# A change to a kernel

A Trainium2 kernel in raw Bass. Each change is traced through the code before it is run; then its result is given, and at the end why.

## The inputs

From the reference program:

~~~python
kernel_name = 'mk_decoder_postln_d1_seqx_r8_51a411'
~~~

The reference program's inputs, by name, type and shape:

~~~text
x: float32 [4, 256, 256]
ctx_512: float32 [4, 256, 64]
L0_attn_Wq: float32 [256, 256]
L0_attn_Wk: float32 [256, 64]
L0_attn_Wv: float32 [256, 64]
L0_attn_Wo: float32 [256, 256]
L0_xattn_W0: float32 [8, 64, 32]
L0_xattn_a_self0: float32 [8, 32]
L0_xattn_a_neigh0: float32 [8, 32]
L0_xattn_b0: float32 [8, 32]
L0_xattn_W1: float32 [8, 256, 32]
L0_xattn_a_self1: float32 [8, 32]
L0_xattn_a_neigh1: float32 [8, 32]
L0_xattn_b1: float32 [8, 32]
L0_ffn_gate_w: float32 [256, 8]
L0_ffn_gate_b: float32 [8]
L0_ffn_w1: float32 [8, 256, 1024]
L0_ffn_b1: float32 [8, 1024]
L0_ffn_w2: float32 [8, 1024, 256]
L0_ffn_b2: float32 [8, 256]
~~~

## The kernel

This version passes the check below. Parts that the changes do not touch are left out, as marked.

~~~python
from contextlib import ExitStack
import concourse.bass as bass
from concourse import mybir
F32 = mybir.dt.float32
BF16 = mybir.dt.bfloat16
F16 = mybir.dt.float16
U32 = mybir.dt.uint32
I32 = mybir.dt.int32
ALU = mybir.AluOpType
ACT = mybir.ActivationFunctionType
AX = mybir.AxisListType
P = 128
B, S, D = 4, 256, 256
N = B * S
T = N // P
H, HKV, DK = 32, 8, 8
G = H // HKV
GH, GO, FIN = 8, 32, 64
E, F = 8, 1024
SCALE = float(DK) ** -0.5
MASK_VAL = -10000000000.0
EPS = 1e-5
Q_PART = (0, 0, 0, 1, 1, 2)
K_PART = (0, 1, 2, 0, 1, 0)
DATA_ROWS = 8 * len(Q_PART)
MAX_ROWS = 2
SLOTS = 3
SLOT_ROWS = N + P
TILES = 2 * N // P + E - 1
UP = 64.0
ROW = D + 2
LAYERS = ((0, 0), (1, 0), (0, 1), (1, 1), (2, 0), (3, 0), (2, 1), (3, 1))
UNITS = 8 * len(LAYERS)
STEPS = UNITS + 9
RING = 5
def spread(b, first, per, skip=0):
    return {(b, j // SLOTS, j % SLOTS): first + (j - skip) // per for j in range(skip, HKV * SLOTS)}
S_STEP = {**spread(2, 5, 3), **spread(3, 23, 4)}
# ... lines 39 to 49 stand in the diff
def bc(ap, axis, n):
    a = ap.unsqueeze(axis)
    shape = list(a.shape)
    shape[axis] = n
    return a.to_broadcast(shape)
def bank_uses():
# ... lines 56 to 61 stand in the diff
        if k % 8 == 0 and 1 <= nxt - 1 < len(LAYERS):
            uses.append(("feat", nxt - 1))
        if k % 8 == 5:
            if nxt < len(LAYERS):
# ... lines 66 to 73 stand in the diff
    with ExitStack() as ctx:
        def sb(name, shape, dt=F32):
            return ctx.enter_context(nc.sbuf_tensor(name, shape, dt))
        def sem(name):
            return ctx.enter_context(nc.semaphore(name))
        ps = ctx.enter_context(nc.psum_tensor("ps", [P, 8, 512], F32))
        SB, EB, PB, OB, MB = (0, 1), (2, 3), (4, 5), 6, 7
        PROJ = (4, 2)
        w1 = sb("w1", [P, E, 2, F])
        w2 = sb("w2", [P, E, 8, D])
        work = sb("work", [P, 10752])
        def carver(area):
            at = [0]
            def carve(shape, dt=F32):
                size = 1
                for n in shape[1:]:
                    size *= n
                words = size if dt in (F32, U32, I32) else size // 2
                ap = area[0:shape[0], at[0]:at[0] + words]
                at[0] += words
                assert at[0] <= area.shape[1], (at[0], shape)
                if dt is not F32:
                    ap = ap.bitcast(dt)
                names = "abcdef"[:len(shape) - 1]
                if len(shape) == 2:
                    return ap
                return ap.rearrange("p (" + " ".join(names) + ") -> p " + " ".join(names),
                                    **{n: v for n, v in zip(names[1:], shape[2:])})
            return carve
        carve = carver(w1[:, :, :, :].rearrange("p e k f -> p (e k f)"))
        cmask = carve([P, 2, P])
        umat = carve([P, P])
        ropeq = carve([P, 2, S])
        ropek = carve([32, 2, S])
        xT = carve([P, 2, N])
        wq = carve([P, 2, 256])
        wk = carve([P, 2, 64])
        wv = carve([P, 2, 64])
        avec = carve([P, 4, D])
        watmp = carve([P, D])
        rc = carve([P, 2, 2, S])
        rs = carve([P, 2, 2, S])
        rot = carve([P, 2, 2, S])
        qp = carve([P, B, 3, 2, S], BF16)
        kp = carve([32, B, 3, 2, S], BF16)
        carve = carver(w2[:, 2:E].rearrange("p e k f -> p (e k f)"))
        QS = carve([P, 2, 16, S], BF16)
        PT = carve([P, 2, SLOTS, 512])
        V = carve([P, T, HKV, DK])
        VW = carve([P, 2, 2 * HKV, 32])
        ones_w = carve([P, 4, 32])
        x_sb = carve([P, 2, 2, D])
        mneg = carve([P, 2, 2, 16])
        mb = carve([P, 2, 2, MAX_ROWS, 16], BF16)
        mT = carve([64, 2, S], BF16)
        orv = carve([P, S])
        attnT = carve([P, 2, S])
        wo = carve([P, 2, D])
# ... lines 132 to 167 left out
        before = sb("before", [P, P], BF16)
# ... lines 169 to 193 left out
        nT = sb("nT", [P, 2, S], BF16)
# ... lines 195 to 311 left out
        def pb_wait(pe, *key):
# ... lines 313 to 318 left out
            elif kind == "nT":
# ... lines 320 to 326 left out
            else:
                pe.wait_ge(z_read, LAYERS[at][0] + 1)
# ... lines 329 to 476 left out
        def _(pool):
            nc.gpsimd.memset(ones_b[:, :], 1.0).then_inc(ones_set, 1)
            nc.gpsimd.memset(KS[:, :, :, :, :].rearrange("p b a g n -> p (b a g n)").bitcast(U32), 0).then_inc(rows_clear, 1)
            pool.wait_ge(rows_clear, 1)
            for par in range(2):
                nc.gpsimd.memset(KS[64 * par + 32:64 * par + 64, :, par, :, :], 1.0).then_inc(ones_ready, 1)
            pool.wait_ge(ones_ready, 2)
            nc.gpsimd.memset(VW[:, :, :, :], 0.0).then_inc(ones_ready, 1)
            nc.gpsimd.memset(ones_w[:, :, :], 0.0).then_inc(ones_ready, 1)
            pool.wait_ge(ones_ready, 4)
            for c in range(4):
                nc.gpsimd.memset(ones_w[:, c, DK * c:DK * c + DK], 1.0).then_inc(vw_ready, 1)
            nc.gpsimd.memset(mhalf[:, :], -0.5).then_inc(pool_step, 1)
            pool.wait_ge(ld_const, 16 * 7)
            nc.gpsimd.tensor_copy(ident_b[:, :], ident[:, :]).then_inc(consts_ready, 1)
            nc.gpsimd.tensor_copy(maskS[:, :], cmask[:, 0, :]).then_inc(consts_ready, 1)
            nc.gpsimd.tensor_copy(maskT[:, :], cmask[:, 1, :]).then_inc(consts_ready, 1)
            nc.gpsimd.tensor_copy(before[:, :], umat[:, :]).then_inc(consts_ready, 1)
            nc.gpsimd.memset(delta[:, :, :].rearrange("p h n -> p (h n)").bitcast(U32), 0).then_inc(consts_ready, 1)
            nc.gpsimd.memset(nT[:, :, :].rearrange("p l n -> p (l n)").bitcast(U32), 0).then_inc(consts_ready, 1)
            pool.wait_ge(consts_ready, 6)
            nc.gpsimd.tensor_copy(delta[0:24, :, :], bc(delta8[:, :], 2, P)).then_inc(consts_ready, 1)
            nc.gpsimd.memset(run[:, :], 0.0).then_inc(consts_ready, 1)
            nc.gpsimd.memset(mone[:, :], -1.0).then_inc(ids_ready, 1)
            nc.gpsimd.memset(zero[:, :], 0.0).then_inc(ids_ready, 1)
            pool.wait_ge(ids_ready, 2)
            nc.gpsimd.tensor_copy(zero[:, D:D + 1], ids[:, T:T + 1]).then_inc(zero_ready, 1)
            nc.gpsimd.tensor_copy(x2e[:, :, D:D + 1], ids[:, 0:T].unsqueeze(2)).then_inc(ids_ready, 1)
            pool.wait_ge(ids_ready, 3)
            steps = [1]
            def inverse_root(k, n, at):
                at = slice(at, at + n)
                pool.wait_ge(var_ready, k + 1)
                nc.gpsimd.tensor_scalar(vare[:, at], mv[:, at, 1], EPS, None, ALU.add).then_inc(pool_step, 1)
                steps[0] += 1
                pool.wait_ge(pool_step, steps[0])
                nc.gpsimd.tensor_tensor(rstd[:, at], vare[:, at], mhalf[:, at], ALU.pow).then_inc(rstd_ready, 1)
            def windows(b):
                if b >= 2:
                    pool.wait_ge(pv_done, HKV * (b - 1))
                for c in range(4):
                    nc.gpsimd.tensor_copy(VW[:, b % 2, c::4, DK * c:DK * c + DK],
                                          V[:, 2 * b:2 * b + 2].rearrange("p t g d -> p (t g) d")[:, c::4, :]
                                          ).then_inc(vw_ready, 1)
            pool.wait_ge(v_done, 1)
            windows(0)
            inverse_root(norm_x1(0), 2, 0)
            windows(1)
            def scatter(b, i, k):
                pool.wait_ge(slots_ready, b + 1)
                nc.gpsimd.indirect_dma_start(
                    out=xd, out_offset=bass.IndirectOffsetOnAxis(ap=slot[:, 2 * b + i, k:k + 1], axis=0),
                    in_=x2e[:, 2 * b + i, :], in_offset=None).then_inc(scattered, 16)
            def scale_p(n):
                pool.wait_ge(p_ready, n + 1)
                wait(pool, p_scaled, n - 1)
                nc.gpsimd.tensor_tensor(grv[:, n % 2, :], psums[:, n % RING, :], mone[:, :], ALU.pow).then_inc(recip_ready, 1)
                pool.wait_ge(recip_ready, n + 1)
                for i in range(2):
# ... lines 536 to 542 stand in the diff
                if n == 8:
                    windows(2)
                if n == 26:
                    windows(3)
                scale_p(n)
                if n == 49:
                    pool.wait_ge(padded, 16 * E)
                if 49 <= n < 53:
                    scatter(0, (n - 49) // 2, (n - 49) % 2)
            for i in range(2):
                for k in range(2):
                    scatter(1, i, k)
            inverse_root(norm_x2(3), 2, 2)
            pool.wait_ge(x2_ready, B)
            nc.gpsimd.memset(sel[:, :, :], 0.0).then_inc(sel_clear, 1)
            nc.gpsimd.memset(brow[:, :], 0.0).then_inc(sel_clear, 1)
            for b in range(2, B):
                for i in range(2):
                    for k in range(2):
                        scatter(b, i, k)
            pool.wait_ge(rt_in, 80)
            def expert(n):
                return pool.value_load(tab[0:1, bass.ds(n, 1)], min_val=0, max_val=E - 1)
            def select(par, e):
                nc.gpsimd.tensor_copy(sel[0:16, par, :], selc[:, bass.ds(e, 1)].to_broadcast([16, P])).then_inc(sel_ready, 1)
            def stored_before(n, par):
                pool.wait_ge(dest_ready, n + 1)
                wait(pool, y_stored[1 - par], 8 * (n + par))
                pool.wait_ge(y_out, n + 1)
            def store_tile(n, par):
                nc.gpsimd.indirect_dma_start(
                    out=yd, out_offset=bass.IndirectOffsetOnAxis(ap=dest[:, par:par + 1], axis=0),
                    in_=ys[:, par, :], in_offset=None).then_inc(y_stored[par], 16)
            def step(n, par):
                e = expert(n)
                stored_before(n - 2, par)
                pool.wait_ge(y_full, n - 1)
                select(par, e)
                store_tile(n - 2, par)
            pool.wait_ge(sel_clear, 2)
            pool.wait_ge(tab_ready, 2)
            for n in range(2):
                select(n, expert(n))
            step(2, 0)
            tiles_of(pool, step)
            step(21, 1)
            step(22, 0)
            for n in (21, 22):
                stored_before(n, n % 2)
                store_tile(n, n % 2)
            def add_first(part):
                tiles = slice(2 * part, 2 * part + 2)
                pool.wait_ge(first_weighted, part + 1)
                nc.gpsimd.tensor_tensor(x2[:, tiles, :], x2[:, tiles, :], yg[:, tiles, 0, :], ALU.add).then_inc(first_added, 1)
            inverse_root(2 * B, 2, 0)
            add_first(2)
            inverse_root(2 * B + 1, 2, 2)
            add_first(3)
# ... lines 601 to 603 left out
        def _(act):
# ... lines 605 to 616 left out
                        else:
                            act.wait_ge(rem_a, 4 * c + kind + 1)
                        nc.scalar.activation(dst[:, part], rot[0:(P, 32)[kind], kind], ACT.Copy).then_inc(part_a, 1)
            split(0)
            split(1)
            split(2)
            act.wait_ge(ones_ready, 1)
            act.wait_ge(v_ready, 1)
            nc.scalar.activation(V[:, :, :, :], ps[:, MB, :].rearrange("p (t g d) -> p t g d", t=T, g=HKV),
                                 ACT.Copy).then_inc(v_done, 1)
            def exps(b, g, units=range(SLOTS)):
                for u in units:
                    k = (b * HKV + g) * SLOTS + u
                    act.wait_ge(t_full, k + 1)
                    if b * HKV + g >= 2:
                        act.wait_ge(pv_done, b * HKV + g - 1)
                    nc.scalar.activation(PT[:, g % 2, u, :], ps[:, SB[k % 2], :], ACT.Exp,
                                         scale=SCALE).then_inc(t_free, 1)
            def copy_maxima(b):
                act.wait_ge(mt_full, b + 1)
                nc.scalar.activation(mT[:, b % 2, :], ps[0:64, pb_bank("mt", b), 0:S // 2].bitcast(BF16), ACT.Copy).then_inc(mt_free, 1)
            def fifth(j):
                act.wait_ge(nb_full, j + 1)
                nc.scalar.activation(nfifth[:, j % 2].rearrange("p a j -> p (a j)"), ps[:, EB[j % 2], :], ACT.Copy,
                                     scale=0.2).then_inc(nb_fifth, 1)
            def gexp(n):
                act.wait_ge(masked, n + 1)
                for i in range(2):
                    ins = nc.scalar.activation(es[:, n % RING, i, :], es[:, n % RING, i, :], ACT.Exp, scale=-1.0,
                                               bias=mx[:, n % RING, i:i + 1],
                                               accum_out=psums[:, n % RING, i:i + 1])
                ins.then_inc(p_ready, 1)
            def pt_copy(n):
                act.wait_ge(pt_full, n + 1)
                if n >= 6:
                    act.wait_ge(agg_done, (n // 2 - 3) // 2 + 1)
                nc.scalar.activation(PTg[:, n // 2 % 3, :, :, n % 2, :], ps[:, pb_bank("p", n), :].rearrange(
                    "p (h j i) -> p h j i", h=2, j=2), ACT.Copy).then_inc(pt_copied, 1)
            def high_w1(e):
                if e == 0:
                    for c in range(B):
                        for par in range(2):
                            act.wait_ge(parts_out[c][par], 2 * 16)
                    act.wait_ge(v_ready, 1)
                    act.wait_ge(wa_ready, 6)
                    act.wait_ge(consts_ready, 8)
                act.wait_ge(w1_in[e % 2], 16 * (e // 2 + 1))
                nc.scalar.activation(W1[:, e, :, 0, :], w1raw[:, e % 2], ACT.Copy, scale=UP).then_inc(w1_high, 1)
            def high_w2(e):
                act.wait_ge(w2_in[e], 16)
                act.wait_ge(w1_split, E)
                if 2 <= e < E:
                    act.wait_ge(w2_low, e - 1)
                    act.wait_ge(w2_high, e - 1)
                nc.scalar.activation(W2[:, e, :, 0, :], w2raw(e), ACT.Copy, scale=UP).then_inc(w2_high, 1)
            def steps():
                for k in range(STEPS):
                    li, r = divmod(k, 8)
# ... lines 675 to 681 stand in the diff
                    if 0 <= k - 3 < UNITS:
                        pt_copy(k - 3)
                    for b, g, u in slots[2:]:
                        exps(b, g, [u])
                    for b in at_step(MT_STEP, k):
                        copy_maxima(b)
                    if r in (0, 4) and 1 <= li <= len(LAYERS):
# ... lines 689 to 696 stand in the diff
                        high_w2(W2_STEP[k])
                    if k - 1 in X2_STEP:
                        copy_x2(X2_STEP[k - 1])
                    if k - 4 in X2_STEP and k < UNITS or k == 70:
                        route_exp(X2_STEP[k - 4] if k < UNITS else 2)
            def copy_feat(li):
                act.wait_ge(feat_full, li + 1)
                wait(act, agg_done, 2 * (li - 1))
                nc.scalar.activation(feat[:, li % 2], ps[:, pb_bank("feat", li), :].rearrange("p (a d) -> p a d", a=2), ACT.Copy
                                     ).then_inc(feat_in, 1)
            def elu_parts(li, g):
                act.wait_ge(agg_done, 2 * li + g + 1)
                wait(act, h_ready, 2 * li + g)
                nc.scalar.activation(zb[:, :], ps[:, MB, S * g:S * g + S], ACT.Identity, bias=bT[:, LAYERS[li][1], g:g + 1]
                                     ).then_inc(z_drained, 1)
                act.wait_ge(z_drained, 2 * li + g + 1)
                nc.scalar.activation(zm[:, :], zb[:, :], ACT.Relu, scale=-1.0).then_inc(zneg, 1)
                act.wait_ge(zneg, 2 * li + g + 1)
                nc.scalar.activation(zm[:, :], zm[:, :], ACT.Exp, scale=-1.0).then_inc(zexp, 1)
            def copy_x2(b):
                act.wait_ge(x2_turned, b + 1)
                nc.scalar.activation(x2T[:, :, :], ps[:, route_bank(b), :].rearrange("p (a d) -> p a d", a=2), ACT.Copy
                                     ).then_inc(x2T_ready, 1)
            def route_exp(b):
                act.wait_ge(lexp_in, b + 1)
                nc.scalar.activation(prob[:, :, :], lg[:, :, :], ACT.Exp).then_inc(lexp, 1)
            copy_maxima(0)
            split(3)
            for g in range(HKV):
                exps(0, g)
                if g == 5:
                    copy_feat(0)
            copy_maxima(1)
            fifth(0)
            for g in range(2):
                exps(1, g)
            steps()
            copy_x2(B - 1)
            route_exp(B - 1)
            act.wait_ge(braw_in, 16)
            nc.scalar.activation(braw, braw, ACT.Copy, scale=UP).then_inc(bhigh, 1)
            act.wait_ge(bhigh, 1)
            act.wait_ge(sel_clear, 2)
            nc.scalar.activation(brow[0:16, :], braw, ACT.Copy).then_inc(bhigh, 1)
            high_w2(E - 2)
            high_w2(E - 1)
            def gelu_tile(n, par):
                e = act.value_load(tab[0:1, bass.ds(n, 1)], min_val=0, max_val=E - 1)
                for half in range(2):
                    cols = slice(512 * half, 512 * half + 512)
                    act.wait_ge(h_full, 2 * n + half + 1)
                    wait(act, gl_done, 2 * n + half - 1)
                    for f in range(4 * half, 4 * half + 4):
                        ins = nc.scalar.activation(hid[:, P * f:P * f + P], ps[:, 2 + 2 * par + half, P * (f % 4):P * (f % 4) + P],
                                                   ACT.Gelu_apprx_tanh, bias=b1T[:, bass.ds(e * 8 + f, 1)], scale=1.0 / UP)
                    ins.then_inc(g_done, 1)
                    act.wait_ge(g_done, 2 * n + half + 1)
                    wait(act, y_full, n - 1)
                    nc.scalar.activation(gp[:, par, 0, 4 * half:4 * half + 4, :].rearrange("p k n -> p (k n)"), hid[:, cols],
# ... lines 756 to 773 left out
        def _(dve):
# ... lines 775 to 812 left out
            def low_w1(e):
                dve.wait_ge(w1_high, e + 1)
                nc.vector.scalar_tensor_tensor(out=W1[:, e, :, 1, :], in0=w1raw[:, e % 2], scalar=UP, in1=W1[:, e, :, 0, :],
                                               op0=ALU.mult, op1=ALU.subtract).then_inc(w1_split, 1)
# ... lines 817 to 838 left out
            def normalise(b, half):
                dve.wait_ge(pv_done, HKV * b + 4 * half + 4)
                link(nc.vector.reciprocal(orv[:, :], ps[:, OB, S:2 * S]))
                nc.vector.tensor_tensor(attnT[:, half, :], ps[:, OB, 0:S], orv[:, :], ALU.mult).then_inc(o_free, 1)
# ... lines 843 to 866 left out
            def graph_out(b):
                dve.wait_ge(z_turned, b + 1)
                rows = x2[:, 2 * b:2 * b + 2, :]
                z = ps[:, pb_bank("z", LAYERS.index((b, 1))), :].rearrange("p (a d) -> p a d", a=2)
# ... lines 871 to 876 left out
                dve.wait_ge(x2_ready, b + 1)
            def sn_parts(li):
                dve.wait_ge(sn_full, li + 1)
                sn = ps[:, pb_bank("sn", li), 0:32].rearrange("p (t s h) -> p t s h", t=2, s=2)
                wait(dve, masked, 8 * (li - 1))
                wait(dve, nT_full, li)
                nc.vector.tensor_scalar(sself[:, li % 2], sn[:, :, 0, :], -0.8, None, ALU.mult)
                link(nc.vector.tensor_copy(nparts[:, :, 0, :], sn[:, :, 1, :]))
                nc.vector.tensor_tensor(nrest[:, :, :], sn[:, :, 1, :], nparts[:, :, 0, :], ALU.subtract).then_inc(sn_read, 1)
                dve.wait_ge(sn_read, li + 1)
                link(nc.vector.tensor_copy(nparts[:, :, 1, :], nrest[:, :, :]))
                nc.vector.tensor_tensor(nparts[:, :, 2, :], nrest[:, :, :], nparts[:, :, 1, :], ALU.subtract
                                        ).then_inc(nparts_ready, 1)
            def n_turned(li):
                dve.wait_ge(nT_full, li + 1)
                wait(dve, nb_full, 4 * (li - 1))
                if li == 0:
                    dve.wait_ge(consts_ready, 8)
                nc.vector.tensor_copy(nT[0:24, li % 2], ps[0:24, pb_bank("nT", li), 0:S // 2].bitcast(BF16)).then_inc(nT_read, 1)
            def mask_max(n):
                li, hp, it = unit(n)
                b = LAYERS[li][0]
                dve.wait_ge(nb_fifth, n // 2 + 1)
                bank = ps[:, EB[n // 2 % 2], :].rearrange("p (i j) -> p i j", i=2)
                slope = es[:, n % RING] if it == 0 else bank
                wait(dve, pt_full, n - RING + 1)
                for i in range(2):
                    ins = nc.vector.scalar_tensor_tensor(
                        out=slope[:, i, :], in0=bank[:, i, :],
                        scalar=sself[:, li % 2, it, 2 * hp + i:2 * hp + i + 1], in1=nfifth[:, n // 2 % 2, i, :],
                        op0=ALU.add, op1=ALU.min)
                ins.then_inc(slope_done, 1)
                dve.wait_ge(slope_done, n + 1)
                for i in range(2):
                    ins = nc.vector.tensor_tensor_reduce(
                        out=es[:, n % RING, i, :], in0=slope[:, i, :], in1=Mt[:, b % 2, it, :], scale=1.0,
                        scalar=3.0e38, op0=ALU.add, op1=ALU.min, accum_out=mx[:, n % RING, i:i + 1])
                ins.then_inc(masked, 1)
            def elu_out(li, g):
                b, L = LAYERS[li]
                dve.wait_ge(zexp, 2 * li + g + 1)
                if L == 0 and b >= 1:
                    dve.wait_ge(feat_full, LAYERS.index((b - 1, 1)) + 1)
                if L == 1:
                    wait(dve, z_turned, b)
                nc.vector.scalar_tensor_tensor(out=(h1T, zT)[L][:, g, :], in0=zm[:, :], scalar=-1.0, in1=zb[:, :],
                                               op0=ALU.add, op1=ALU.max).then_inc(h_ready, 1)
            def steps():
                for k in range(STEPS):
                    li, r = divmod(k, 8)
                    for b in at_step(OUT_STEP, k - 1):
                        if b != 2:
                            attn_norm(b)
                    if k < UNITS:
                        mask_max(k)
                    if li >= 1 and r in (1, 5):
                        elu_out(li - 1, r // 4)
                    if k == 69:
# ... lines 935 to 942 stand in the diff
                        graph_norm(LAYERS[li - 2][0])
                    for b, g, u in at_step(S_STEP, k):
                        maxima(b, g, [u])
                        if g == HKV - 1 and u == SLOTS - 1:
                            maxima_parts(b)
                    for b, half in at_step(NORM_STEP, k):
                        normalise(b, half)
                    for b in at_step(OUT_STEP, k):
# ... lines 951 to 958 stand in the diff
                        if k - 3 in X2_STEP:
                            route_logits(X2_STEP[k - 3])
                        if k - 5 in X2_STEP:
                            route_choose(X2_STEP[k - 5])
                        if k - 7 in X2_STEP:
                            route_slots(X2_STEP[k - 7])
            def route_logits(b):
                dve.wait_ge(logit_ready, b + 1)
                nc.vector.tensor_tensor(lg[:, :, :], ps[:, route_bank(b), 0:2 * E].rearrange("p (t e) -> p t e", t=2),
                                        bc(gb[:, :], 1, 2), ALU.add).then_inc(logits_read, 1)
                dve.wait_ge(logits_read, b + 1)
                link(nc.vector.tensor_reduce(lmax[:, :], lg[:, :, :], AX.X, ALU.max))
                link(nc.vector.tensor_tensor(lg[:, :, :], lg[:, :, :], bc(lmax[:, :], 2, E), ALU.subtract))
                nc.vector.tensor_copy(lmax[:, :], lmax[:, :]).then_inc(lexp_in, 1)
            def route_choose(b):
                dve.wait_ge(lexp, b + 1)
                link(nc.vector.tensor_reduce(lsum[:, :], prob[:, :, :], AX.X, ALU.add))
                link(nc.vector.reciprocal(lsum[:, :], lsum[:, :]))
                link(nc.vector.tensor_tensor(prob[:, :, :], prob[:, :, :], bc(lsum[:, :], 2, E), ALU.mult))
                for i in range(2):
                    link(nc.vector.max(top[:, i, :], prob[:, i, :]))
                    link(nc.vector.max_index(topi[:, i, :], top[:, i, :], prob[:, i, :]))
                link(nc.vector.tensor_copy(topf[:, :, :], topi[:, :, 0:2]))
                for i in range(2):
                    link(nc.vector.tensor_tensor(oh[:, 2 * b + i], bc(iota_e, 1, 2), bc(topf[:, i, :], 2, E), ALU.is_equal))
                nc.vector.tensor_tensor(chosen[:, :, :], oh[:, 2 * b:2 * b + 2, 0, :], oh[:, 2 * b:2 * b + 2, 1, :], ALU.add).then_inc(chosen_ready, 1)
                link(nc.vector.tensor_copy(x2e[:, 2 * b:2 * b + 2, D + 1:D + 2], topf[:, :, 0:1]))
                link(nc.vector.tensor_tensor(wsum[:, :], top[:, :, 0], top[:, :, 1], ALU.add))
                link(nc.vector.reciprocal(wsum[:, :], wsum[:, :]))
                link(nc.vector.scalar_tensor_tensor(out=wk2[:, 2 * b:2 * b + 2, :], in0=top[:, :, 0:2], scalar=1.0 / UP,
                                                    in1=bc(wsum[:, :], 2, 2), op0=ALU.mult, op1=ALU.mult))
            def route_slots(b):
                dve.wait_ge(rank_ready, b + 1)
                link(nc.vector.tensor_tensor(pos[:, :, :], ps[:, route_bank(b), 0:2 * E].rearrange("p (t e) -> p t e", t=2),
                                             bc(run[:, :], 1, 2), ALU.add))
                nc.vector.tensor_tensor(run[:, :], run[:, :], ps[:, route_bank(b), 2 * E:3 * E], ALU.add).then_inc(ranks_read, 1)
                link(nc.vector.tensor_tensor(pos[:, :, :], pos[:, :, :], bc(first_e, 1, 2), ALU.add))
                for i in range(2):
                    link(nc.vector.tensor_tensor(ohp[:, i], oh[:, 2 * b + i], bc(pos[:, i, :], 1, 2), ALU.mult))
                link(nc.vector.tensor_reduce(slotf[:, 2 * b:2 * b + 2, :], ohp[:, :, :, :], AX.X, ALU.add))
                nc.vector.tensor_copy(slot[:, 2 * b:2 * b + 2, :], slotf[:, 2 * b:2 * b + 2, :]).then_inc(slots_ready, 1)
                dve.wait_ge(slots_ready, b + 1)
                dve.wait_ge(ranks_read, b + 1)
            def tables():
                link(nc.vector.tensor_tensor(big[:, 0:E, :], bc(run[:, :], 2, E), bc(tile_j, 1, E), ALU.is_gt))
                link(nc.vector.tensor_reduce(tiles_e[:, :], big[:, 0:E, :], AX.X, ALU.add))
                nc.vector.tensor_scalar(jump_e[:, :], tiles_e[:, :], -float(P), float(SLOT_ROWS), ALU.mult, ALU.add)
                link(nc.vector.tensor_tensor(big[:, 0:E, :], upto, bc(tiles_e[:, :], 1, E), ALU.mult))
                link(nc.vector.tensor_reduce(end_e[:, :], big[:, 0:E, :], AX.X, ALU.add))
                link(nc.vector.tensor_scalar(capped[:, :], tau, end_e[:, E - 1:E], None, ALU.min))
                link(nc.vector.tensor_tensor(big[:, :, :], bc(capped[:, :], 2, E), bc(end_e[:, :], 1, TILES), ALU.is_gt))
                link(nc.vector.tensor_reduce(te[:, :], big[:, :, :], AX.X, ALU.add))
                nc.vector.tensor_copy(tab[:, 0:TILES], te[:, :]).then_inc(tab_ready, 1)
                link(nc.vector.tensor_tensor(big2[:, :, :], big[:, :, :], bc(jump_e[:, :], 1, TILES), ALU.mult))
                link(nc.vector.tensor_reduce(jumps[:, :], big2[:, :, :], AX.X, ALU.add))
                link(nc.vector.scalar_tensor_tensor(out=jumps[:, :], in0=capped[:, :], scalar=float(P), in1=jumps[:, :],
                                                    op0=ALU.mult, op1=ALU.add))
                nc.vector.tensor_copy(tab[:, TILES:2 * TILES], jumps[:, :]).then_inc(tab_ready, 1)
# ... lines 1017 to 1029 left out
            for g in range(2, HKV):
                maxima(1, g)
                if g == 5:
                    n_turned(0)
# ... lines 1034 to 1064 left out
            def low_half(n, par, half):
                g = gp[:, par, :, 4 * half:4 * half + 4, :].rearrange("p s k n -> p s (k n)")
                dve.wait_ge(gh_done, 2 * n + half + 1)
                nc.vector.tensor_tensor(g[:, 1, :], hid[:, 512 * half:512 * half + 512], g[:, 0, :], ALU.subtract
# ... lines 1069 to 1121 left out
        def _(pe):
# ... lines 1123 to 1151 left out
            def scores(b, g, units=range(SLOTS)):
                par, gg = g // 4, g % 4
                rows = slice(0, 64 if b == 0 and par == 0 else P)
                if gg == 0 and 0 in units:
                    for half in range(2) if b > 0 and par == 0 else (par,):
                        pe.wait_ge(stacks_in[b][half], 16 * (6 if b < 2 else 7))
# ... lines 1158 to 1242 left out
            def attn_proj(b):
                pe.wait_ge(o_free, 2 * (b + 1))
                pe.wait_ge(ld_w, 16)
                for qt in range(2):
                    for k in range(2):
                        ins = nc.tensor.matmul(ps[:, OB, 256 * qt:256 * qt + 256], attnT[:, k, 128 * qt:128 * qt + 128],
                                               wo[:, k, :], start=(k == 0), stop=(k == 1))
                ins.then_inc(wo_ready, 1)
# ... lines 1251 to 1254 left out
            def self_neigh(li):
                kt, src, _, wa = layer_in(*LAYERS[li])
                if LAYERS[li][1] == 1:
# ... lines 1258 to 1264 left out
            def features(li):
                kt, src, w, _ = layer_in(*LAYERS[li])
                pb_wait(pe, "feat", li)
                for it in range(2):
                    for k in range(kt):
                        ins = nc.tensor.matmul(ps[:, pb_bank("feat", li), 256 * it:256 * it + 256], src(k, it), w(k),
                                               start=(k == 0), stop=(k == kt - 1))
                ins.then_inc(feat_full, 1)
            def turn_n(li):
                pe.wait_ge(nparts_ready, li + 1)
                pb_wait(pe, "nT", li)
                dst = ps[0:24, pb_bank("nT", li), 0:S // 2].bitcast(BF16)
                for it in range(2):
                    ins = nc.tensor.transpose(dst[:, 128 * it:128 * it + 128], nparts[:, it].rearrange("p a h -> p (a h)"),
                                              ident_b[:, :])
                ins.then_inc(nT_full, 1)
            def spread_n(j):
                li, hp = j // 4, j % 4
                pe.wait_ge(nT_read, li + 1)
                if j < 2:
                    pe.wait_ge(s_free, 2 * HKV * SLOTS)
                wait(pe, masked, 2 * j - 2)
                for i in range(2):
                    ins = nc.tensor.matmul(ps[:, EB[j % 2], S * i:S * i + S], delta[:, 2 * hp + i, :], nT[:, li % 2, :],
                                           start=True, stop=True)
                ins.then_inc(nb_full, 1)
            def turn_p(n):
                pe.wait_ge(p_scaled, n + 1)
                pb_wait(pe, "p", n)
                for i in range(2):
                    for jt in range(2):
                        c0 = 256 * i + 128 * jt
                        ins = nc.tensor.transpose(ps[:, pb_bank("p", n), c0:c0 + 128], es[:, n % RING, i, 128 * jt:128 * jt + 128],
                                                  ident[:, :])
                ins.then_inc(pt_full, 1)
            def agg(li, g):
                pe.wait_ge(pt_copied, 8 * li + 4 * g + 4)
                pe.wait_ge(feat_in, li + 1)
                wait(pe, z_drained, 2 * li + g)
                for jt in range(2):
                    for c in range(4):
                        h = 4 * g + c
                        ins = nc.tensor.matmul(ps[GO * c:GO * c + GO, MB, S * g:S * g + S],
                                               feat[:, li % 2, jt, GO * h:GO * h + GO],
                                               PTg[:, (4 * li + 2 * g + c // 2) % 3, c % 2, jt].rearrange("p t i -> p (t i)"),
                                               start=(jt == 0), stop=(jt == 1), skip_group_check=True)
                ins.then_inc(agg_done, 1)
            def turn_z(li):
                pe.wait_ge(h_ready, 2 * li + 2)
                pb_wait(pe, "z", li)
                for it in range(2):
                    for g in range(2):
                        ins = nc.tensor.transpose(ps[:, pb_bank("z", li), D * it + P * g:D * it + P * g + P],
                                                  zT[:, g, P * it:P * it + P], ident[:, :])
                ins.then_inc(z_turned, 1)
            def steps():
                for k in range(STEPS):
                    nxt, r = k // 8 + 1, k % 8
                    slots = [(scores, key) for key in at_step(S_STEP, k)] + [(scores_t, key) for key in at_step(T_STEP, k)]
                    for b in at_step(MT_STEP, k):
# ... lines 1325 to 1332 stand in the diff
                        values(b, g)
                    for units, (b, g, u) in slots[2:]:
                        units(b, g, [u])
                    if r == 7 and k < UNITS:
                        agg(k // 8, 0)
                    if r == 3 and k >= 8:
                        agg(k // 8 - 1, 1)
                    if r == 0 and 1 <= k // 8 < len(LAYERS):
                        features(k // 8)
                    if r == 5:
                        if nxt < len(LAYERS):
                            self_neigh(nxt)
# ... lines 1345 to 1356 stand in the diff
                        if k - 2 in X2_STEP:
                            logits(X2_STEP[k - 2])
                        if k - 6 in X2_STEP:
                            ranks(X2_STEP[k - 6])
                    if k == 67:
                        logits(2)
            def turn_x2(b):
                pe.wait_ge(x2_ready, b + 1)
                pe.wait_ge(x1_ready, B)
                wait(pe, ranks_read, b - 1)
                turn(ps[:, route_bank(b), :], x2[:, 2 * b:2 * b + 2, :]).then_inc(x2_turned, 1)
            def logits(b):
                pe.wait_ge(x2T_ready, b + 1)
                for i in range(2):
                    for k in range(2):
                        ins = nc.tensor.matmul(ps[:, route_bank(b), E * i:E * i + E], x2T[:, k, 128 * i:128 * i + 128], gw[:, k, :],
                                               start=(k == 0), stop=(k == 1))
                ins.then_inc(logit_ready, 1)
            def ranks(b):
                pe.wait_ge(chosen_ready, b + 1)
                pe.wait_ge(logits_read, b + 1)
                nc.tensor.matmul(ps[:, route_bank(b), 0:E], before[:, :], chosen[:, 0, :], start=True, stop=True)
                nc.tensor.matmul(ps[:, route_bank(b), E:2 * E], before[:, :], chosen[:, 1, :], start=True, stop=False)
                nc.tensor.matmul(ps[:, route_bank(b), E:2 * E], ones_b[:, :], chosen[:, 0, :], start=False, stop=True)
                nc.tensor.matmul(ps[:, route_bank(b), 2 * E:3 * E], ones_b[:, :], chosen[:, 0, :], start=True, stop=False)
                nc.tensor.matmul(ps[:, route_bank(b), 2 * E:3 * E], ones_b[:, :], chosen[:, 1, :], start=False, stop=True
                                 ).then_inc(rank_ready, 1)
            for g in range(HKV):
                scores(0, g)
            turn_maxima(0)
            keep_warm(8)
            for g in range(HKV + 1):
                if g < HKV:
                    scores_t(0, g)
                if g >= 1:
                    values(0, g - 1)
                if g == 4:
                    pe.wait_ge(rt_in, 80)
                    pe.wait_ge(ld_gat, 16 * 8)
                    pe.wait_ge(wa_ready, 6)
                    self_neigh(0)
                    features(0)
                if g >= 3:
                    scores(1, g - 3)
                if g == 7:
                    turn_n(0)
            for g in range(6, HKV):
                scores(1, g)
            attn_proj(0)
            turn_maxima(1)
            spread_n(0)
            for g in range(2):
                scores_t(1, g)
            steps()
            turn_x2(B - 1)
            logits(B - 1)
            ranks(B - 2)
            ranks(B - 1)
# ... lines 1415 to 1424 left out
            def mm1(n, par):
# ... lines 1426 to 1428 left out
                for half in range(2):
                    wait(pe, g_done, 2 * n + half - 3)
                    for f in range(4):
                        for k in range(2):
                            for xs, ws in ((0, 0), (1, 0), (0, 1)):
                                c0 = 512 * half + P * f
                                ins = nc.tensor.matmul(ps[:, 2 + 2 * par + half, P * f:P * f + P], w[:, k, ws, c0:c0 + P],
# ... lines 1436 to 1469 left out
def kernel(**inputs):
# ... lines 1471 to 1475 left out
    i = {k.replace("L0_", ""): np.asarray(v) for k, v in inputs.items()}
# ... lines 1477 to 1517 left out
    got = run(nc, [{"in_" + k: v for k, v in arrays.items()}], core_ids=[0])
    return got.results[0]["out_0_dram"].reshape(B, S, D)
~~~

## The check

Each version is built for the chip and then run in the instruction-level simulator with its race detector on. The run must end, and the outputs must be finite and agree with the reference within bounds. A version can fail by a data race, a semaphore race, a deadlock, NaN or inf, wrong values, a read of memory that it has not written, or a refusal by the build. The simulator fills memory that was never written with NaN and refuses most reads of bytes that still belong to an earlier tile. The race detector takes semaphore waits and drains, with what follows from them, as order. Queue order serves between TensorE's matmuls and transposes, except in the row-tile case below; on another engine it does not order a compute instruction's write after an earlier compute instruction's read, whatever the distance. It also counts as data races, when nothing orders them, two engines on one PSUM bank and 32-partition quadrant, reads included; two matmuls from different row tiles of one tiling mode into one bank and quadrant; and two Pool instructions in which different Q7 cores both read or both write the same 16 partitions, the cores being counted from each operand's start partition. A wait on an engine's compute instruction covers its earlier compute instructions. Most reads of SBUF or PSUM bytes last written under another tensor's name are refused, padding included.

## Change 1, to the kernel above

~~~diff
--- before.py
+++ after.py
@@ -39,11 +39,13 @@
 T_STEP = {**spread(1, 0, 4, 2 * SLOTS), **spread(2, 15, 3), **spread(3, 31, 4)}
 V_STEP = {(1, 0): 0, (1, 1): 0, **{(b, g): k + 1 for (b, g, u), k in T_STEP.items() if u == SLOTS - 1}}
 MT_STEP = {2: 13, 3: 29}
-NORM_STEP = {(1, 0): 3, (1, 1): 6, (2, 0): 20, (2, 1): 24, (3, 0): 35, (3, 1): 38}
-OUT_STEP = {1: 7, 2: 25, 3: 39}
+NORM_STEP = {(1, 0): 3, (1, 1): 5, (2, 0): 20, (2, 1): 24, (3, 0): 35, (3, 1): 37}
+WO_STEP = {1: 6, 2: 24, 3: 38}
+OUT_STEP = {1: 6, 2: 25, 3: 38}
 W1_STEP = {11: 0, 13: 1, 15: 2, 17: 3, 19: 4, 21: 5, 27: 6, 29: 7}
 W2_STEP = {42: 0, 45: 1, 48: 2, 51: 3, 54: 4, 57: 5}
 LOW_AFTER = 2
+W1_LOW_STEP = {k + LOW_AFTER + (k % 8 == 5): e for k, e in W1_STEP.items()}
 X2_STEP = {41: 0, 49: 1, 65: 2}
 def at_step(table, k):
     return [key for key, step in table.items() if step == k]
@@ -56,6 +58,8 @@
     uses = [("mt", 0), ("sn", 0), ("feat", 0), ("nT", 0), ("mt", 1)]
     for k in range(STEPS):
         uses += [("mt", b) for b in at_step(MT_STEP, k)]
+        if k % 8 == 6 and k // 8 + 1 < len(LAYERS):
+            uses.append(("nT", k // 8 + 1))
         if 0 <= k - 3 < UNITS:
             uses.append(("p", k - 3))
         nxt = k // 8 + 1
@@ -66,8 +70,6 @@
                 uses.append(("sn", nxt))
             if nxt >= 2 and LAYERS[nxt - 2][1] == 1:
                 uses.append(("z", nxt - 2))
-        if k % 8 == 6 and nxt < len(LAYERS):
-            uses.append(("nT", nxt))
     return uses
 PB_USES = bank_uses()
 def decoder_layer(nc, t, out):
@@ -536,7 +538,7 @@
                     ins = nc.gpsimd.tensor_scalar(es[:, n % RING, i, :], es[:, n % RING, i, :], grv[:, n % 2, i:i + 1], None, ALU.mult)
                 ins.then_inc(p_scaled, 1)
             for n in range(UNITS):
-                for b in at_step(OUT_STEP, n):
+                for b in at_step(OUT_STEP, n - 1):
                     inverse_root(norm_x1(b), 2, 0)
                 if n in (30, 38, 62):
                     inverse_root(norm_x2((30, 38, 62).index(n)), 2, 2)
@@ -675,7 +677,7 @@
                     slots = at_step(T_STEP, k)
                     if 1 <= k <= UNITS:
                         gexp(k - 1)
-                    if r in (1, 3, 5) and k + 1 < UNITS:
+                    if r in (1, 3, 5, 7) and k + 1 < UNITS:
                         fifth((k + 1) // 2)
                     for b, g, u in slots[:2]:
                         exps(b, g, [u])
@@ -689,8 +691,6 @@
                         elu_parts(li - 1, r // 4)
                     if r == 0 and 1 <= li < len(LAYERS):
                         copy_feat(li)
-                    if r == 7 and li + 1 < len(LAYERS):
-                        fifth((k + 1) // 2)
                     if k in W1_STEP:
                         high_w1(W1_STEP[k])
                     if k in W2_STEP:
@@ -935,8 +935,6 @@
                         route_logits(2)
                     if r == 6 and li + 1 < len(LAYERS):
                         sn_parts(li + 1)
-                    if r == 7 and li + 1 < len(LAYERS):
-                        n_turned(li + 1)
                     if r == 6 and li >= 1 and LAYERS[li - 1][1] == 1:
                         graph_out(LAYERS[li - 1][0])
                     if r == 0 and li >= 2 and LAYERS[li - 2][1] == 1:
@@ -951,8 +949,10 @@
                         attn_out(b)
                     if k == OUT_STEP[2] + 2:
                         attn_norm(2)
-                    if k - LOW_AFTER in W1_STEP:
-                        low_w1(W1_STEP[k - LOW_AFTER])
+                    if r == 6 and li + 1 < len(LAYERS):
+                        n_turned(li + 1)
+                    if k in W1_LOW_STEP:
+                        low_w1(W1_LOW_STEP[k])
                     if k - LOW_AFTER in W2_STEP:
                         low_w2(W2_STEP[k - LOW_AFTER])
                     if k < UNITS:
@@ -1325,8 +1325,12 @@
                         turn_maxima(b)
                     if r in (0, 2, 4) and k + 2 < UNITS:
                         spread_n(k // 2 + 1)
+                    if r == 6 and nxt < len(LAYERS):
+                        turn_n(nxt)
                     if 0 <= k - 3 < UNITS:
                         turn_p(k - 3)
+                    for b in at_step(WO_STEP, k):
+                        attn_proj(b)
                     for units, (b, g, u) in slots[:2]:
                         units(b, g, [u])
                     for b, g in at_step(V_STEP, k):
@@ -1345,12 +1349,7 @@
                         if nxt >= 2 and LAYERS[nxt - 2][1] == 1:
                             turn_z(nxt - 2)
                     if r == 6 and nxt < len(LAYERS):
-                        turn_n(nxt)
-                    if r == 7 and nxt < len(LAYERS):
                         spread_n(4 * nxt)
-                    for b, half in at_step(NORM_STEP, k):
-                        if half == 1:
-                            attn_proj(b)
                     if k in X2_STEP:
                         turn_x2(X2_STEP[k])
                     if k < UNITS:
~~~

### Trace

1. The hunks, in diff order.
 - Tables: NORM_STEP (1,1) goes 6→5 and (3,1) goes 38→37. WO_STEP {1:6, 2:24, 3:38} is new. OUT_STEP becomes {1:6, 2:25, 3:38}. W1_LOW_STEP is new.
 - bank_uses: ("nT", nxt) moves ahead of ("p", k-3), altering the rotation of PB banks 4 and 5.
 - Pool: inverse_root for x1 comes one unit later (var_ready, rstd_ready).
 - ACT: `fifth` for r == 7 moves earlier in its step (EB bank, nfifth, nb_fifth).
 - DVE: n_turned moves from r 7 to the end of r 6 (nT, nT_read), and low_w1 follows the new table (W1, w1_split).
 - PE: turn_n moves ahead of turn_p. attn_proj moves to WO_STEP, ahead of slots (bank OB, wo_ready). spread_n(4*nxt) moves from r 7 to r 6.

2. Does the PB rotation still match PE issue order? At k=6 the list gives nT 1, then p 3. PE issues turn_maxima, spread_n (r 0, 2, 4 only), turn_n(1), then turn_p(3). The guards are the same: r == 6 and nxt < 8. At k=62, nxt = 8, so neither side emits. The two orders agree.

3. Does turn_n(1) at k=6 wait on something later on PE? It needs `nparts_ready` 2, from DVE sn_parts(1) at k=6. Ahead of that on DVE stand mask_max(6) and sn_full 2, the latter from self_neigh(1) at PE step 5. mask_max(6) waits nb_fifth 4: fifth(3) on ACT at k=5, fed by spread_n(3) on PE at k=4. Nothing here lies behind turn_n.

4. n_turned(1) waits nT_full 2, then raises nT_read to 2, and spread_n(4) late in PE step 6 needs it. DVE work before n_turned at k=6 includes the maxima of step 6 and attn_out(1). The PE scores of step 6 and attn_proj(1) all precede spread_n(4). spread_n(4) also waits masked 6, reached by mask_max(5). This is free of a cycle. Reuse of nT[li % 2] is held by `wait(dve, nb_full, 4 * (li - 1))`.

5. fifth(4) on ACT at k=7 waits nb_full 5, from spread_n(4) in PE step 6. nfifth[0] was last read by masks 4 and 5, and spread_n(4) had waited masked 6, so the overwrite is ordered.

6. Pool: inverse_root(norm_x1(1)) now runs at n=7, after scale_p(6), which needs p_ready 7. ACT gexp(6) at its step 7 needs only mask_max(6) and ACT step 6. DVE attn_norm(1) at k=7 waits for that root. ACT step 6 needs pt_full 4 and the step 6 transposed scores on PE, none of which needs DVE step 7. At k=38 graph_out(1) precedes attn_out(3) on DVE, matching Pool's units 38 and 39.

7. low_w1 steps: W1_STEP 11, 13, 15, 17, 19, 21, 27, 29 give 13, 16, 17, 19, 21, 24, 29, 32, still in order of e. The raw buffer alternates e % 2: high_w1(3) at 17 follows low_w1(1) at 16, and high_w1(7) at 29 follows low_w1(5) at 24. The loading queue's lines are left out, but this order leaves room for them.

8. attn_proj first trip, b=1. PE at k=6 waits `pe.wait_ge(o_free, 2 * (b + 1))` = 4. The fourth increment is normalise(1,1), DVE k=5, which waits pv_done 16. T_STEP (1,7,2) has j=23, so (23-6)//4 = 4, and V_STEP (1,7) = 5. On PE the values of step 5 come before slots[2:]. DVE maxima of step 5 cover (2,0,0), (2,0,1), (2,0,2), whose scores PE can issue without normalise. This trip closes.

9. Last trip, b=3. T_STEP (3,7,2) is 31 + 23//4 = 36, so V_STEP is 37, normalise(3,1) is in DVE step 37 and attn_proj(3) in PE step 38. The producer is one step ahead of the consumer, as for b=1.

10. Middle trip, b=2. WO_STEP[2] = 24 and NORM_STEP (2,1) = 24: the same step. PE at k=24 runs turn_p(21), then attn_proj(2), which waits o_free 6. Increments so far are two for b=0, two for b=1 and (2,0) at step 20, giving 5. The sixth is normalise(2,1) in DVE step 24. What stands ahead of it on DVE?

11. In DVE step 24 the loop `for b, g, u in at_step(S_STEP, k): maxima(b, g, [u])` precedes `for b, half in at_step(NORM_STEP, k)`. S_STEP for b=3 is spread(3, 23, 4): step 24 holds j = 4..7, that is (3,1,1), (3,1,2), (3,2,0), (3,2,1). Does PE issue those scores before attn_proj(2)? The new line `for b in at_step(WO_STEP, k): attn_proj(b)` stands above `for units, (b, g, u) in slots[:2]`, and slots[2:] is lower still. No other printed call issues scores(3, ...) earlier; the prologue covers b=0 and b=1 only.

12. The body of maxima is left out, but it reduces these score banks, so it must follow their matmuls. The cycle is: PE attn_proj(2) waits for normalise(2,1); normalise(2,1) is behind maxima(3,1,[1]) on DVE; that waits for scores(3,1,[1]), behind attn_proj(2) on PE. Before the change, attn_proj stood after all slots of the step, so the loop was open. The Trainium skill (TensorE page) states that matmuls start and complete in program order, and a blocked wait holds the PE stream, so the scores cannot pass it.

13. Other faults met before step 24: the moved accesses in steps 2 to 8 close on semaphores, with no new unordered pair seen. The stop at step 24 does not depend on timing. The forecast is that PE and DVE stall there for ever, with ACT and Pool then starving behind them.

Verdict before the run: it deadlocks (chance of passing: 4 in 100).

### Result

The version deadlocked.

~~~text
DeadlockException: Deadlock detected!
simulate(): machine quiescent with 12 timeline(s) still parked — deadlock:
  Core 0: DVE waits for PE, PE waits for DVE.
  The program has branches, so an instruction said to be still to come may never run.
  Core 0: DVE is stuck at I-3451 (TensorReduce, kernel.py:830): s_full (Sem137) is 76 and must be >= 77. PE I-5846 (Matmult, kernel.py:1180) would add 1, but comes 7 instructions after I-5838, where PE is stuck; 19 more instructions would add to it.
  Core 0: PE is stuck at I-5838 (EventSemaphore, just before kernel.py:1248): o_free (Sem150) is 5 and must be >= 6. DVE I-3461 (TensorTensor, kernel.py:842) would add 1, but comes 5 instructions after I-3451, where DVE is stuck; 2 more instructions would add to it.
  Core 0: SP is stuck at I-199 (DMACopy, kernel.py:407): w1_split (Sem191) is 5 and must be >= 6. DVE I-3463 (TensorScalarPtr, kernel.py:815) 
~~~

## Trying a fix

Steps 10 to 12 found this: PE, inside attn_proj(2), has o_free 5 and needs 6, while DVE, in a maxima reduction, has s_full 76 and needs 77, the score (3,1,1). WO_STEP[2] = 24 equals NORM_STEP (2,1), so WO_STEP[2] must follow it, as for b=1 and b=3.

~~~diff
--- before.py
+++ after.py
@@ -41,5 +41,5 @@
 MT_STEP = {2: 13, 3: 29}
 NORM_STEP = {(1, 0): 3, (1, 1): 5, (2, 0): 20, (2, 1): 24, (3, 0): 35, (3, 1): 37}
-WO_STEP = {1: 6, 2: 24, 3: 38}
+WO_STEP = {1: 6, 2: 25, 3: 38}
 OUT_STEP = {1: 6, 2: 25, 3: 38}
 W1_STEP = {11: 0, 13: 1, 15: 2, 17: 3, 19: 4, 21: 5, 27: 6, 29: 7}
~~~

PE now issues every score of step 24 before it waits for normalise(2,1), whose values ended in PE step 23. attn_proj(2) in step 25 still serves attn_out(2) in DVE step 25, and Pool takes its root at n=26. Bank OB is next needed by values(3,0) at step 32. The main risk is a later fault of the moved turn_n, n_turned or low_w1 that this stop hid; the printed waits show none. Chance of passing: 87 in 100.

The patched version passed the check.

The pass confirms that PE and DVE get through step 24 and that the moved `turn_n`, `n_turned` and `low_w1` hold together in the simulator; the patched version was not run on a chip. The patch cures the fault. It gives up only the placing of `attn_proj(2)` in step 24; the hoist above the slots stays. No other entry of `WO_STEP` needs mending. No hunk was tested alone.

## Why change 1 failed

An in-order engine that waits holds back all its later work, so a wait may stand early only if its producer needs nothing behind it. The printed step tables and loops decide this. Before the change, `attn_proj(b)` stood below `slots[2:]`, so normalise and projection could share a step.

A chip would hang too (not run): the hang page of the Trainium skill lists an unsatisfiable set of semaphore waits as a cause.

The trace in hindsight. The forecast was right. Steps 10 to 12 decided it, and they hold. One item of step 1 is false as a general statement: `inverse_root` for x1 comes one unit later only for b=2 (25 to 26). For b=1 and b=3 the lower `OUT_STEP` and the `n - 1` cancel, and it stays at units 7 and 39, so the "now" of step 6 marks no move. Step 6 also names transposed scores of PE step 6, but `T_STEP` has no entry at 6: those of b=1 end at step 4 and those of b=2 begin at 15. The verdict rested on neither point. Step 12 rested on the left-out body of `maxima`, and the `TensorReduce` stuck on `s_full` settles it. Step 7 left the raw weight buffer's reload open because the loading lines are left out; the patched version keeps that table and passes, which settles it for the simulator. For the moves of steps 2 to 6, 8 and 9, which it keeps as well, the pass shows no race or deadlock there.

To carry over. When a wait is moved ahead of other work inside a software-pipelined step, check whether its producer on the other engine sits, in the same step or a later one, behind something fed by the work just overtaken, directly or through a third engine. Do this for every entry of the step table, since here b=1 and b=3 had a step of slack and b=2 had none.
